# A change to a kernel

A Trainium2 kernel in raw Bass. Each change is traced through the code before it is run; then its result is given, and at the end why.

## The inputs

The reference program's inputs, by name, type and shape:

~~~text
L0_attn_x: float32 [8, 512, 128]
L0_attn_Wq: float32 [128, 128]
L0_attn_bq: float32 [128]
L0_attn_Wk: float32 [128, 128]
L0_attn_bk: float32 [128]
L0_attn_Wv: float32 [128, 128]
L0_attn_bv: float32 [128]
L0_attn_Wl: float32 [128, 128]
L0_attn_bl: float32 [128]
L0_attn_Wo: float32 [128, 128]
L0_attn_bo: float32 [128]
L0_ffn_w_router: float32 [128, 8]
L0_ffn_w1: float32 [8, 128, 512]
L0_ffn_b1: float32 [8, 512]
L0_ffn_w2: float32 [8, 512, 128]
L0_ffn_b2: float32 [8, 128]
L1_attn_W_in: float32 [128, 512]
L1_attn_W_conv: float32 [256, 1, 3]
L1_attn_W_xproj: float32 [256, 96]
L1_attn_W_dt: float32 [64, 256]
L1_attn_b_dt: float32 [256]
L1_attn_W_out: float32 [256, 128]
L1_attn_ln_g: float32 [256]
L1_attn_ln_b: float32 [256]
L1_ffn_router_w: float32 [128, 16]
L1_ffn_gate_w: float32 [16, 128, 64]
L1_ffn_up_w: float32 [16, 128, 64]
L1_ffn_down_w: float32 [16, 64, 128]
L1_ffn_shared_gate_w: float32 [128, 128]
L1_ffn_shared_up_w: float32 [128, 128]
L1_ffn_shared_down_w: float32 [128, 128]
~~~

## The kernel

This version passes the check below. Parts that the changes do not touch are left out, as marked.

~~~python
from contextlib import ExitStack
import concourse.bass as bass
from concourse import mybir
ALU = mybir.AluOpType
ACT = mybir.ActivationFunctionType
F32 = mybir.dt.float32
F32R = mybir.dt.float32r
BF16 = mybir.dt.bfloat16
I32 = mybir.dt.int32
AX_X = mybir.AxisListType.X
P = 128
B, T, E = 8, 512, 128
TILES = T // P
NE0, HID = 8, 512
HC = HID // P
NE1, FE = 16, 64
PAIRS = NE1 // 2
H, HD = 16, 8
HG = 4
DI, DS, DTR = 256, 16, 64
DC = DI // P
EPS = 1e-5
BIG = 1e30
RSQRT_MAGIC = float(0x5F3759DF)
V_B1, V_B2 = 0, 32
V_BQ, V_BK, V_BV, V_BL = 40, 41, 42, 43
V_BDT, V_G, V_B = 44, 46, 48
NVEC = 50
N_ROWS, N_WEIGHTS = 9, 19
PHASES = ("moe0", "attn", "moe0", "moe1", "ssm", "moe1")
class Chain:
    def __init__(self, eng, sem, per):
        self.eng, self.sem, self.per, self.k, self.base = eng, sem, per, 0, 0
    def begin(self, n):
        self.base, self.k = n * self.per, 0
    def __call__(self, ins):
        self.k += 1
        ins.then_inc(self.sem, 1)
        self.eng.wait_ge(self.sem, self.base + self.k)
    def end(self):
        assert self.k == self.per, (self.k, self.per)
def build(nc, a, out, phases=PHASES):
    nc.disable_value_cache = True
    with ExitStack() as ctx:
        def sb(name, shape, dt=F32):
            return ctx.enter_context(nc.sbuf_tensor(name, shape, dt))
        def sem(name):
            return ctx.enter_context(nc.semaphore(name))
        bank = [ctx.enter_context(nc.psum_tensor(f"bank{i}", [P, 512], F32)) for i in range(8)]
# ... lines 50 to 86 left out
        def new_phase():
            mem["part"].close()
            mem["phase"].close()
            mem["now"] = "phase"
        def new_part():
            mem["part"].close()
            mem["now"] = "part"
        def view(rows, cols, dt=F32):
            mem["count"] += 1
            return mem[mem["now"]].enter_context(nc.sbuf_tensor(f"shared{mem['count']}", [rows, cols], dt))[:, :]
# ... lines 97 to 105 left out
        LN_STEPS = 14
        def x_of(b):
            return x_res[:, bass.ds(b * TILES, TILES), :]
        def need(eng, semaphore, value):
            if not isinstance(value, int) or value > 0:
                eng.wait_ge(semaphore, value)
        def prior(b):
            return b - 1 if isinstance(b, int) else (b * (B - 3) + 1) // (B - 2)
        def flat(v):
            return v.rearrange("p a b -> p (a b)")
        def rsqrt(chain, v):
            chain(nc.vector.tensor_scalar(rs_t[:].bitcast(I32), v.bitcast(I32), 1, None, ALU.arith_shift_right))
            chain(nc.vector.tensor_scalar(rs_y[:].bitcast(I32), rs_t[:].bitcast(I32), -1.0, RSQRT_MAGIC, ALU.mult, ALU.add))
            for _ in range(3):
                chain(nc.vector.tensor_tensor(rs_t[:], rs_y[:], rs_y[:], ALU.mult))
                chain(nc.vector.scalar_tensor_tensor(out=rs_t[:], in0=rs_t[:], scalar=-0.5, in1=v, op0=ALU.mult, op1=ALU.mult))
                chain(nc.vector.scalar_tensor_tensor(out=rs_y[:], in0=rs_t[:], scalar=1.5, in1=rs_y[:], op0=ALU.add, op1=ALU.mult))
        def norm_a(v, f, b):
            chain = Chain(v, ln_chain, LN_STEPS)
            chain.begin(f)
            x = x_of(b)
            need(v, xn_ready, f)
            if isinstance(f, int):
                need(v, x_upd, f - B + 1)
                if f == 1:
                    v.wait_ge(x_rest, 16)
            for i in range(TILES):
                last = nc.vector.bn_stats(stats[:, i, :], x[:, i, :])
            chain(last)
            nc.vector.nop(nofuse=True)
            for i in range(TILES):
                last = nc.vector.bn_aggr(mv[:, i, :], stats[:, i, :])
            chain(last)
            chain(nc.vector.tensor_scalar(var[:], mv[:, :, 1], EPS, None, ALU.add))
            return chain
        def norm_b(chain):
            rsqrt(chain, var[:])
            chain.end()
        def norm_c(v, f, b):
            x = x_of(b)
            need(v, xnT_ps, f)
            for i in range(TILES):
                last = nc.vector.tensor_scalar(xn[:, i, :], x[:, i, :], mv[:, i, 0:1], rs_y[:, i:i + 1], ALU.subtract, ALU.mult)
            last.then_inc(xn_ready, 1)
        def norm_dve(v, f, b):
            norm_b(norm_a(v, f, b))
            norm_c(v, f, b)
        def norm_pe(f):
            need(nc.tensor, xn_ready, f + 1)
            need(nc.tensor, xnT_ready, f)
            for i in range(TILES):
                last = nc.tensor.transpose(bank[7][:, i * P:(i + 1) * P], xn[:, i, :], ident[:])
            last.then_inc(xnT_ps, 1)
        def norm_act(f, par):
            nc.scalar.wait_ge(xnT_ps, f + 1)
            nc.scalar.copy(xnT[par][:], bank[7][:]).then_inc(xnT_ready, 1)
        def after_phases(eng, n):
            if n:
                eng.wait_ge(x_upd, B * n)
        def sequences(eng, body, c0=0):
            body(c0, 0, True, False)
            with eng.Fori(0, (B - 2) // 2) as i:
                body(2 * i + (c0 + 1), 1, False, False)
                body(2 * i + (c0 + 2), 0, False, False)
            body(c0 + B - 1, 1, False, True)
        def load_weights(q):
            r1 = lambda v: v.rearrange("(o n) -> o n", o=1)
# ... lines 173 to 190 left out
        def moe_phase(n, kind):
            ne = NE0 if kind == 0 else NE1
            c0 = B * phases[:n].count(phases[n])
            f0 = B * n - c0
            names = ("xh_ready", "xl_ready", "w_hi", "w_lo", "hh_ready", "hl_ready", "hp_ready",
                     "lg_ready", "z_ready", "th_ready", "coef_ready", "ct_ps", "ct_sb", "row_loaded", "bc_ready", "bc_half",
# ... lines 197 to 202 left out
            IT = PAIRS + 1
# ... lines 204 to 214 left out
            else:
                silu = [view(P, T) for _ in range(2)]
                gh, gl = (view(P, 2 * IT * P, F32R).rearrange("p (k j m) -> p k j m", k=2, j=IT) for _ in range(2))
            wr = wr0 if kind == 0 else wr1
            RT_STEPS = 18
            ROW_DMAS = 1 if kind == 0 else 2
            wide = lambda m: m[:].unsqueeze(2).to_broadcast([P, TILES, ne])
            def router_pe(b, par):
                nc.tensor.wait_ge(xnT_ready, f0 + b + 1)
                need(nc.tensor, s["ct_sb"], b)
                if not isinstance(b, int) or b > 1:
                    nc.tensor.wait_ge(x_upd, f0 + b - 1)
                for i in range(TILES):
                    last = nc.tensor.matmul(bank[6][:, i * ne:(i + 1) * ne], xnT[par][:, i * P:(i + 1) * P], wr[:, 0:ne],
                                            start=True, stop=True)
                last.then_inc(s["lg_ready"], 1)
            def coef_pe(b):
                nc.tensor.wait_ge(s["coef_ready"], b + 1)
                for i in range(TILES):
                    last = nc.tensor.transpose(bank[6][0:ne, i * P:(i + 1) * P], coef[:, i, 0:ne], ident[:])
                last.then_inc(s["ct_ps"], 1)
            def router_act(b):
                nc.scalar.wait_ge(s["z_ready"], b + 1)
                nc.scalar.activation(rt_th[:, :, 0:ne], lg[:, :, 0:ne], ACT.Tanh, scale=0.5).then_inc(s["th_ready"], 1)
            def coef_act(b):
                nc.scalar.wait_ge(s["ct_ps"], b + 1)
                need(nc.scalar, s["row_loaded"], 16 * ROW_DMAS * b)
                nc.scalar.copy(coefT[0:ne, :], bank[6][0:ne, :]).then_inc(s["ct_sb"], 1)
            z, q, r, sel, th = (m[:, :, 0:ne] for m in (lg, rt_a, rt_b, rt_c, rt_th))
            def router_a(v, b):
                chain = Chain(v, s["rt_chain"], RT_STEPS)
                chain.begin(b)
                ps = bank[6][:, 0:TILES * ne].rearrange("p (i e) -> p i e", i=TILES)
                v.wait_ge(s["lg_ready"], b + 1)
                need(v, s["coef_ready"], b)
                chain(nc.vector.tensor_reduce(rt_m[:], ps, AX_X, ALU.max))
                nc.vector.tensor_tensor(z, ps, wide(rt_m), ALU.subtract).then_inc(s["z_ready"], 1)
                v.wait_ge(s["z_ready"], b + 1)
                chain(nc.vector.tensor_scalar(q, z, 0.0, None, ALU.is_equal))
                chain(nc.vector.tensor_tensor(q, q, first[:, :, 0:ne], ALU.mult))
                chain(nc.vector.tensor_reduce(rt_n[:], q, AX_X, ALU.max))
                chain(nc.vector.tensor_tensor(sel, q, wide(rt_n), ALU.is_equal))
                return chain
            def router_b(chain):
                chain(nc.vector.scalar_tensor_tensor(out=r, in0=sel, scalar=-BIG, in1=z, op0=ALU.mult, op1=ALU.add))
                chain(nc.vector.tensor_reduce(rt_m[:], r, AX_X, ALU.max))
                chain(nc.vector.tensor_tensor(q, r, wide(rt_m), ALU.is_equal))
                chain(nc.vector.tensor_tensor(q, q, first[:, :, 0:ne], ALU.mult))
                chain(nc.vector.tensor_reduce(rt_n[:], q, AX_X, ALU.max))
                chain(nc.vector.tensor_tensor(q, q, wide(rt_n), ALU.is_equal))
                chain(nc.vector.tensor_tensor(sel, q, sel, ALU.add))
            def router_c(v, b, chain):
                v.wait_ge(s["th_ready"], b + 1)
                chain(nc.vector.tensor_scalar(r, th, -1.0, 1.0, ALU.mult, ALU.add))
                chain(nc.vector.reciprocal(r, r))
                chain(nc.vector.scalar_tensor_tensor(out=r, in0=th, scalar=1.0, in1=r, op0=ALU.add, op1=ALU.mult))
                chain(nc.vector.tensor_reduce(rt_n[:], r, AX_X, ALU.add))
                chain(nc.vector.reciprocal(rt_m[:], rt_n[:]))
                chain(nc.vector.tensor_tensor(r, r, sel, ALU.mult))
                chain.end()
                need(v, s["ct_ps"], b)
                nc.vector.scalar_tensor_tensor(out=coef[:, :, 0:ne], in0=r, scalar=0.5, in1=wide(rt_m), op0=ALU.mult,
                                               op1=ALU.mult).then_inc(s["coef_ready"], 1)
            def router_dve(v, b):
                chain = router_a(v, b)
                router_b(chain)
                router_c(v, b, chain)
            def row_sp(b, par, first_, last_):
                nc.sync.wait_ge(s["ct_sb"], b + 1)
                need(nc.sync, s["bc_ready"], 8 * b)
                for k in range(ROW_DMAS):
                    nc.sync.dma_start(row[0:1, 8 * k:8 * k + 8, :], coefT[k:ne:ROW_DMAS, :]).then_inc(s["row_loaded"], 16)
# ... lines 287 to 295 left out
            def back_pe(b, par):
                nc.tensor.wait_ge(s["ct_sb"], b + 1)
                if kind == 0:
                    nc.tensor.wait_ge(s["mixed"], (NE0 - 1) * (b + 1))
                else:
                    nc.tensor.wait_ge(s["acc_ready"], b + 1)
                for i in range(TILES):
                    last = nc.tensor.transpose(bank[6][:, i * P:(i + 1) * P], acc[par][:, i * P:(i + 1) * P], ident[:])
                last.then_inc(s["back_ready"], 1)
            def back_dve(v, b):
                v.wait_ge(s["back_ready"], b + 1)
                nc.vector.tensor_tensor(flat(x_of(b % B)), bank[6][:], flat(x_of(b % B)), ALU.add).then_inc(x_upd, 1)
            more = n + 1 < len(phases)
            def hi_lo(out_bank, w_hi, w_lo, x_hi, x_lo, start, stop):
                nc.tensor.matmul(out_bank, w_hi, x_hi, start=start, stop=False)
                nc.tensor.matmul(out_bank, w_hi, x_lo, start=False, stop=False)
                return nc.tensor.matmul(out_bank, w_lo, x_hi, start=False, stop=stop)
            def xh_act(b, par):
                nc.scalar.wait_ge(xnT_ready, f0 + b + 1)
                nc.scalar.copy(xh[par][:], xnT[par][:]).then_inc(s["xh_ready"], 1)
            def xl_dve(v, b, par):
                v.wait_ge(s["xh_ready"], b + 1)
                nc.vector.tensor_tensor(xl[par][:], xnT[par][:], xh[par][:], ALU.subtract).then_inc(s["xl_ready"], 1)
            CH = NE0 * HC
            LAG = HC - 1
            def load0(e):
                need(nc.sync, s["w_lo"], NE0 * occ + e - 1)
                nc.sync.dma_start(staged[e % 2][:, 0, :], a["L0_ffn_w1"][e]).then_inc(w_staged[e % 2], 16)
                nc.sync.dma_start(staged[e % 2][:, 1, :].rearrange("p (c o) -> p c o", o=E),
                                  a["L0_ffn_w2"][e].rearrange("(c p) o -> p c o", p=P)).then_inc(w_staged[e % 2], 16)
            def w_hi_act(e):
                nc.scalar.wait_ge(w_staged[e % 2], 32 * (occ * NE0 // 2 + e // 2 + 1))
                nc.scalar.copy(wh[:, e, :, :], staged[e % 2][:]).then_inc(s["w_hi"], 1)
            def w_lo_dve(v, e):
                v.wait_ge(s["w_hi"], NE0 * occ + e + 1)
                nc.vector.tensor_tensor(wl_[:, e, :, :], staged[e % 2][:], wh[:, e, :, :], ALU.subtract).then_inc(s["w_lo"], 1)
            def up0(b, par, k, first_):
                e, c = k // HC, k % HC
                if k == 0:
                    nc.tensor.wait_ge(s["xl_ready"], b + 1)
                if first_ and c == 0:
                    nc.tensor.wait_ge(s["w_lo"], NE0 * occ + e + 1)
                need(nc.tensor, s["act_done"], CH * b + k - 3)
                cols = slice(c * P, (c + 1) * P)
                hi_lo(bank[k % 4][:], wh[:, e, 0, cols], wl_[:, e, 0, cols], xh[par][:], xl[par][:], True, True).then_inc(s["up_ready"], 1)
            def down0(b, k):
                e, c = k // HC, k % HC
                if c < HC - 1:
                    nc.tensor.wait_ge(s["hl_ready"], (HC - 1) * (NE0 * b + e) + c + 1)
                else:
                    nc.tensor.wait_ge(s["hp_ready"], NE0 * b + e + 1)
                if c == 0:
                    need(nc.tensor, s["y_used"], NE0 * b + e - 1)
                cols = slice(c * P, (c + 1) * P)
                hi_lo(bank[4 + e % 2][:], wh[:, e, 1, cols], wl_[:, e, 1, cols], hh[c][:], hl[c][:], c == 0,
                      c == HC - 1).then_inc(s["down_done"], 1)
            def gelu0(b, k):
                e, c = k // HC, k % HC
                nc.scalar.wait_ge(s["up_ready"], CH * b + k + 1)
                if c < HC - 1:
                    need(nc.scalar, s["hl_ready"], (HC - 1) * (NE0 * b + e - 1) + c + 1)
                else:
                    need(nc.scalar, s["hp_ready"], NE0 * b + e)
                nc.scalar.activation(hid[c][:], bank[k % 4][:], ACT.Gelu_apprx_tanh,
                                     bias=vecs[:, V_B1 + k:V_B1 + k + 1]).then_inc(s["act_done"], 1)
                nc.scalar.wait_ge(s["act_done"], CH * b + k + 1)
                need(nc.scalar, s["down_done"], CH * b + k - 3)
                nc.scalar.copy(hh[c][:], hid[c][:]).then_inc(s["hh_ready"], 1)
            def hl_dve(v, b, k):
                e, c = k // HC, k % HC
                v.wait_ge(s["hh_ready"], CH * b + k + 1)
                nc.vector.tensor_tensor(hl[c][:], hid[c][:], hh[c][:], ALU.subtract).then_inc(s["hl_ready"], 1)
            def split_pool(b, e):
                c = HC - 1
                nc.gpsimd.wait_ge(s["hh_ready"], CH * b + HC * (e + 1))
                nc.gpsimd.tensor_tensor(hl[c][:], hid[c][:], hh[c][:], ALU.subtract).then_inc(s["hp_ready"], 1)
            def combine0(v, b, par, e):
                v.wait_ge(s["down_done"], CH * b + HC * (e + 1))
                v.wait_ge(s["bc_ready"], NE0 * b + e + 1)
                into = acc[par] if e == 0 else tmp[e % 2]
                if e:
                    need(v, s["mixed"], (NE0 - 1) * b + (e - 2 if e > 2 else 1 - e))
                nc.vector.scalar_tensor_tensor(out=into[:], in0=bank[4 + e % 2][:], scalar=vecs[:, V_B2 + e:V_B2 + e + 1],
                                               in1=coefB[:, e, :], op0=ALU.add, op1=ALU.mult).then_inc(s["y_used"], 1)
            def mix_pool(b, par, e):
                nc.gpsimd.wait_ge(s["y_used"], NE0 * b + e + 1)
                if e > 1:
                    nc.gpsimd.wait_ge(s["mixed"], (NE0 - 1) * b + e - 1)
                nc.gpsimd.tensor_tensor(acc[par][:], tmp[e % 2][:], acc[par][:], ALU.add).then_inc(s["mixed"], 1)
            def pe0(b, par, first_, last_):
                for k in range(CH):
                    up0(b, par, k, first_)
                    if k >= LAG:
                        down0(b, k - LAG)
                    elif not first_:
                        down0(b - 1, CH - LAG + k)
                    if k == 10 and not first_:
                        back_pe(b - 1, 1 - par)
                    if k == 19 and (more or not last_):
                        norm_pe(f0 + b + 1)
                    if k == 22 and not last_:
                        router_pe(b + 1, 1 - par)
                    if k == 29 and not last_:
                        coef_pe(b + 1)
            def act0(b, par, first_, last_):
                for k in range(CH):
                    if first_ and k % HC == 1 and k // HC + 2 < NE0:
                        w_hi_act(k // HC + 2)
                    gelu0(b, k)
                    if k == 20 and (more or not last_):
                        norm_act(f0 + b + 1, 1 - par)
                    if k == 21 and not last_:
                        xh_act(b + 1, 1 - par)
                    if k == 24 and not last_:
                        router_act(b + 1)
                    if k == 30 and not last_:
                        coef_act(b + 1)
            def dve0(v, b, par, first_, last_):
                for k in range(CH):
                    e, c = k // HC, k % HC
                    if c < HC - 1:
                        hl_dve(v, b, k)
                    if first_ and c == 2 and e + 2 < NE0:
                        w_lo_dve(v, e + 2)
                    if c == 2 and (e or not first_):
                        combine0(v, *((b, par, e - 1) if e else (b - 1, 1 - par, NE0 - 1)))
                    if k == 12 and not first_:
                        back_dve(v, b - 1)
                    if more or not last_:
                        if k == 13:
                            norm = norm_a(v, f0 + b + 1, (b + 1) % B)
                        if k == 15:
                            norm_b(norm)
                        if k == 16:
                            norm_c(v, f0 + b + 1, (b + 1) % B)
                    if not last_:
                        if k == 22:
                            xl_dve(v, b + 1, 1 - par)
                        if k == 24:
                            router = router_a(v, b + 1)
                        if k == 25:
                            router_b(router)
                        if k == 27:
                            router_c(v, b + 1, router)
            def pool0(b, par, first_, last_):
                nc.gpsimd.wait_ge(s["row_loaded"], 16 * (b + 1))
                for e in range(NE0):
                    need(nc.gpsimd, s["y_used"], NE0 * (b - 1) + e + 1)
                    nc.gpsimd.nop(nofuse=True)
                    nc.gpsimd.partition_broadcast(coefB[:, e, :], row[0:1, e, :]).then_inc(s["bc_ready"], 1)
                    split_pool(b, e)
                    if e != 1 and (e or not first_):
                        mix_pool(*((b, par, e - 1) if e else (b - 1, 1 - par, NE0 - 1)))
            def sync0(b, par, first_, last_):
                if first_:
                    load0(2)
                    load0(3)
                row_sp(b, par, first_, last_)
                if first_:
                    for e in range(4, NE0):
                        load0(e)
                    if n == 0:
                        load_weights(nc.sync)
            SPLITS = ((0, 2), (2, IT))
            def g_hi_act():
                for k, (j0, j1) in enumerate(SPLITS):
                    nc.scalar.copy(gh[:, :, j0:j1, :], gate_up[:, :, j0:j1, :]).then_inc(s["w_hi"], 1)
            def g_lo_dve(v, k):
                j0, j1 = SPLITS[k]
                v.wait_ge(s["w_hi"], 2 * occ + k + 1)
                nc.vector.tensor_tensor(gl[:, :, j0:j1, :], gate_up[:, :, j0:j1, :], gh[:, :, j0:j1, :],
                                        ALU.subtract).then_inc(s["w_lo"], 1)
            def up1(b, par, j, first_):
                q = (par + j) % 2
                if j == 0:
                    nc.tensor.wait_ge(s["xl_ready"], b + 1)
                if first_ and j in (0, 2):
                    nc.tensor.wait_ge(s["w_lo"], 2 * occ + j // 2 + 1)
                need(nc.tensor, s["gated"], IT * b + j - 1)
                hi_lo(bank[2 * q][:], gh[:, 0, j, :], gl[:, 0, j, :], xh[par][:], xl[par][:], True, True)
                hi_lo(bank[2 * q + 1][:], gh[:, 1, j, :], gl[:, 1, j, :], xh[par][:], xl[par][:], True, True).then_inc(s["up_ready"], 1)
            def down1(b, par, j):
                if j == 0:
                    nc.tensor.wait_ge(s["gated"], IT * b + 1)
                    need(nc.tensor, s["acc_ready"], b - 1 if c0 else prior(b))
                else:
                    nc.tensor.wait_ge(s["hid_ready"], PAIRS * b + j)
                w = sh_d[:] if j == 0 else down_w[:, j - 1, :]
                nc.tensor.matmul(bank[4 + par][:], w, hid[j % 3][:], start=(j == 0), stop=(j == IT - 1)).then_inc(s["down_done"], 1)
            def silu1(b, par, j):
                q = (par + j) % 2
                nc.scalar.wait_ge(s["up_ready"], IT * b + j + 1)
                nc.scalar.activation(silu[q][:], bank[2 * q][:], ACT.Silu).then_inc(s["act_done"], 1)
            def gate1(v, b, par, j):
                q = (par + j) % 2
                v.wait_ge(s["act_done"], IT * b + j + 1)
                if j == 0:
                    need(v, s["down_done"], IT * b + j - 2)
                    nc.vector.scalar_tensor_tensor(out=hid[0][:], in0=silu[q][:], scalar=0.5, in1=bank[2 * q + 1][:],
                                                   op0=ALU.mult, op1=ALU.mult).then_inc(s["gated"], 1)
                    return
                need(v, s["hid_ready"], PAIRS * b + (j - 2 if j > 2 else 1 - j))
                nc.vector.tensor_tensor(tmp[q][:], silu[q][:], bank[2 * q + 1][:], ALU.mult).then_inc(s["gated"], 1)
                v.wait_ge(s["gated"], IT * b + j + 1)
                v.wait_ge(s["bc_ready"], PAIRS * b + j)
                need(v, s["down_done"], IT * b + j - 2)
                nc.vector.tensor_tensor(hid[j % 3][:], tmp[q][:], coefB[:, j - 1, :], ALU.mult).then_inc(s["hid_ready"], 1)
            def sum1(v, b, par):
                v.wait_ge(s["down_done"], IT * (b + 1))
                nc.vector.tensor_copy(acc[par][:], bank[4 + par][:]).then_inc(s["acc_ready"], 1)
            def pe1(b, par, first_, last_):
                for j in range(IT):
                    up1(b, par, j, first_)
                    if j >= 2:
                        down1(b, par, j - 2)
                    elif not first_:
                        down1(b - 1, 1 - par, IT - 2 + j)
                    if j == 2 and not first_:
                        back_pe(b - 1, 1 - par)
                    if j == 3 and (more or not last_):
                        norm_pe(f0 + b + 1)
                    if j == 4 and not last_:
                        router_pe(b + 1, 1 - par)
                    if j == 7 and not last_:
                        coef_pe(b + 1)
            def act1(b, par, first_, last_):
                for j in range(IT):
                    silu1(b, par, j)
                    if j == 3 and (more or not last_):
                        norm_act(f0 + b + 1, 1 - par)
                        if not last_:
                            xh_act(b + 1, 1 - par)
                    if j == 4 and not last_:
                        router_act(b + 1)
                    if j == 7 and not last_:
                        coef_act(b + 1)
            def dve1(v, b, par, first_, last_):
                for j in range(IT):
                    gate1(v, b, par, j)
                    if j == 1 and not first_:
                        sum1(v, b - 1, 1 - par)
                    if j == 3 and not first_:
                        back_dve(v, b - 1)
                    if more or not last_:
                        if j == 0:
                            norm = norm_a(v, f0 + b + 1, (b + 1) % B)
                        if j == 1:
                            norm_b(norm)
                        if j == 2:
                            norm_c(v, f0 + b + 1, (b + 1) % B)
                    if not last_:
                        if j == 4:
                            router = router_a(v, b + 1)
                        if j == 5:
                            router_b(router)
                        if j == 6:
                            router_c(v, b + 1, router)
                        if j == 7:
                            xl_dve(v, b + 1, 1 - par)
            def tensor(t):
                after_phases(t, n)
                if kind == 1:
                    t.wait_ge(w_loaded, 16 * N_WEIGHTS)
                router_pe(c0, 0)
                coef_pe(c0)
                sequences(t, pe0 if kind == 0 else pe1, c0)
                if kind == 0:
                    for k in range(LAG):
                        down0(c0 + B - 1, CH - LAG + k)
                else:
                    down1(c0 + B - 1, 1, IT - 2)
                    down1(c0 + B - 1, 1, IT - 1)
                back_pe(c0 + B - 1, 1)
            def scalar(c):
                after_phases(c, n)
                xh_act(c0, 0)
                if kind == 0:
                    w_hi_act(0)
                    w_hi_act(1)
                else:
                    c.wait_ge(w_loaded, 16 * N_WEIGHTS)
                    g_hi_act()
                router_act(c0)
                coef_act(c0)
                sequences(c, act0 if kind == 0 else act1, c0)
            def vector(v):
                after_phases(v, n)
                xl_dve(v, c0, 0)
                if kind == 0:
                    w_lo_dve(v, 0)
                    w_lo_dve(v, 1)
                else:
                    g_lo_dve(v, 0)
                    g_lo_dve(v, 1)
                router_dve(v, c0)
                sequences(v, lambda b, par, f, l: (dve0 if kind == 0 else dve1)(v, b, par, f, l), c0)
                if kind == 0:
                    combine0(v, c0 + B - 1, 1, NE0 - 1)
                else:
                    sum1(v, c0 + B - 1, 1)
                back_dve(v, c0 + B - 1)
            def gpsimd(g):
                after_phases(g, n)
                sequences(g, pool0 if kind == 0 else pool1, c0)
                if kind == 0:
                    mix_pool(c0 + B - 1, 1, NE0 - 1)
            def sync(q):
                if kind == 0:
                    load0(0)
                    load0(1)
                if n == 0:
                    q.dma_start(x_res[:, TILES:, :], xv[:, TILES:, :]).then_inc(x_rest, 16)
                after_phases(q, n)
                sequences(q, sync0 if kind == 0 else row_sp, c0)
            return {"tensor": tensor, "scalar": scalar, "vector": vector, "gpsimd": gpsimd, "sync": sync}
        def attn_phase(n):
            f0 = B * n
            names = ("q_ps", "kk_ps", "vv_ps", "k_ps", "v_ps", "q_sb", "kk_sb", "vv_sb", "k_sb", "v_sb", "q_split", "k_split",
                     "q_chain", "k_chain", "zeroed", "m_consts", "qk_ones", "v9_ready", "mx_ready", "mx_read", "m_chain",
                     "m_split", "mT_ps", "mT_sb", "st_ready", "exp_done", "av_done", "o_sb", "oT_ps", "o_tok", "o_chain",
                     "otT_ps", "ot_sb", "z_ready", "x_bo")
            s = {k: sem(f"p{n}_{k}") for k in names}
            saved = {c: sem(f"p{n}_{c}_saved") for c in "qk"}
            ld = [[sem(f"p{n}_qk_loaded{i}{g}") for g in range(H // HG)] for i in range(2)]
            m_ld = [[sem(f"p{n}_m_loaded{i}{g}") for g in range(H // HG)] for i in range(2)]
            new_phase()
            qa = [view(P, H * T, BF16).rearrange("p (h t) -> p h t", h=H) for _ in range(2)]
            ka = [view(P, H * T, BF16).rearrange("p (h t) -> p h t", h=H) for _ in range(2)]
            v_all = view(P, B * TILES * H * (HD + 1)).rearrange("p (n h d) -> p n h d", h=H, d=HD + 1)
            v9 = [view(P, TILES * H * (HD + 1)).rearrange("p (n h d) -> p n h d", h=H, d=HD + 1) for _ in range(2)]
            new_part()
            q_sb, kk_sb, vv_sb, k_sb = (view(P, T) for _ in range(4))
            rest = {"q": view(P, T), "k": view(P, T)}
            parts = {c: [view(P, 3 * T, BF16).rearrange("p (j t) -> p j t", j=3) for _ in range(2)] for c in "qk"}
            new_part()
            probs = [view(P, HG * T).rearrange("p (h t) -> p h t", h=HG) for _ in range(2)]
            o_sb = view(P, T)
            o_tok = view(P, T).rearrange("p (i e) -> p i e", i=TILES)
            ot_sb = view(P, T)
            xbo = view(P, T)
            mneg = view(P, TILES * H).rearrange("p (i h) -> p i h", i=TILES)
            mrest = view(P, TILES * HG).rearrange("p (i h) -> p i h", i=TILES)
            mparts = view(P, TILES * 3 * HG, BF16).rearrange("p (i j h) -> p i j h", i=TILES, j=3)
            rec = view(P, TILES * HG).rearrange("p (i h) -> p i h", i=TILES)
            mT = [[view(3 * HG, T, BF16) for _ in range(H // HG)] for _ in range(2)]
            zero3, ones3 = view(3, T, BF16), view(3, T, BF16)
            scratch = {c: nc.dram_tensor(f"p{n}_{c}_parts", (B, 3, P, T), BF16, kind="Internal").ap() for c in "qk"}
            scale = float(HD) ** -0.5
            STEPS = (H // HG) * TILES
            def pe_a(b, par, first_, last_):
                x = xnT[par][:]
                nc.tensor.wait_ge(xnT_ready, f0 + b + 1)
                for i, (w, ps, sb_) in enumerate(((wq_p[:], "q_ps", "q_sb"), (wk[:], "kk_ps", "kk_sb"), (wv[:], "vv_ps", "vv_sb"))):
                    need(nc.tensor, s[sb_], b)
                    nc.tensor.matmul(bank[i][:], w, x, start=True, stop=True).then_inc(s[ps], 1)
                nc.tensor.wait_ge(s["kk_sb"], b + 1)
                need(nc.tensor, s["k_sb"], b)
                nc.tensor.matmul(bank[3][:], wl_p[:], kk_sb[:], start=True, stop=True).then_inc(s["k_ps"], 1)
                nc.tensor.wait_ge(s["vv_sb"], b + 1)
                need(nc.tensor, s["v_sb"], b)
                for i in range(TILES):
                    last = nc.tensor.matmul(bank[4][:, i * P:(i + 1) * P], vv_sb[:, i * P:(i + 1) * P], wl[:], start=True, stop=True)
                last.then_inc(s["v_ps"], 1)
                if not last_:
                    norm_pe(f0 + b + 1)
            def act_a(b, par, first_, last_):
                def biased(i, ps, dst, at, done, free, count):
                    nc.scalar.wait_ge(s[ps], b + 1)
                    need(nc.scalar, s[free], count)
                    nc.scalar.activation(dst[:], bank[i][:], ACT.Identity, bias=vecs[:, at:at + 1]).then_inc(s[done], 1)
                biased(1, "kk_ps", kk_sb, V_BK, "kk_sb", "k_ps", b)
                biased(2, "vv_ps", vv_sb, V_BV, "vv_sb", "v_ps", b)
                biased(0, "q_ps", q_sb, V_BQ, "q_sb", "q_split", b)
                biased(3, "k_ps", k_sb, V_BL, "k_sb", "k_split", b)
                if not last_:
                    norm_act(f0 + b + 1, 1 - par)
            def split(eng, c, src, b, par):
                eng.wait_ge(s[c + "_sb"], b + 1)
                need(eng, saved[c], 16 * b)
                chain = Chain(eng, s[c + "_chain"], 3)
                chain.begin(b)
                p_, r = parts[c][par], rest[c]
                eng.nop(nofuse=True)
                chain(eng.tensor_copy(p_[:, 0, :], src[:]))
                chain(eng.tensor_tensor(r[:], src[:], p_[:, 0, :], ALU.subtract))
                eng.nop(nofuse=True)
                chain(eng.tensor_copy(p_[:, 1, :], r[:]))
                chain.end()
                eng.tensor_tensor(p_[:, 2, :], r[:], p_[:, 1, :], ALU.subtract).then_inc(s[c + "_split"], 1)
            def dve_a(v, b, par, first_, last_):
                if not last_:
                    norm_dve(v, f0 + b + 1, b + 1)
                v.wait_ge(s["v_ps"], b + 1)
                nc.vector.tensor_tensor(
                    v_all[:, bass.ds(b * TILES, TILES), :, 0:HD], bank[4][:].rearrange("p (i h d) -> p i h d", i=TILES, d=HD),
                    bl_bc[:].rearrange("p (h d) -> p h d", d=HD).unsqueeze(1).to_broadcast([P, TILES, H, HD]),
                    ALU.add).then_inc(s["v_sb"], 1)
                need(v, s["q_split"], b)
                split(nc.vector, "q", q_sb, b, par)
            def pool_a(b, par, first_, last_):
                need(nc.gpsimd, s["k_split"], b)
                split(nc.gpsimd, "k", k_sb, b, par)
            def sp_a(b, par, first_, last_):
                for c in "qk":
                    nc.sync.wait_ge(s[c + "_split"], b + 1)
                    nc.sync.dma_start(scratch[c][bass.ds(b, 1)].rearrange("o j p t -> p (o j) t"), parts[c][par][:]).then_inc(saved[c], 16)
            NLD = 7
            M0, M1 = 6 * HD, 6 * HD + 3
            GB = H // HG
            def load(b, par, g):
                q, k = (scratch[c][bass.ds(b, 1)].rearrange("o j (d h) t -> (o j d) h t", h=H)[:, g * HG:(g + 1) * HG, :] for c in "qk")
                hs = slice(g * HG, (g + 1) * HG)
                for r, j, w in ((0, 0, 3), (3, 1, 2), (5, 2, 1)):
                    src = q[j * HD:(j + 1) * HD].unsqueeze(0).to_broadcast([w, HD, HG, T])
                    nc.sync.dma_start(qa[par][r * HD:(r + w) * HD, hs, :], src).then_inc(ld[par][g], 16)
                for r, j, w in ((0, 0, 3), (3, 0, 2), (5, 0, 1)):
                    nc.sync.dma_start(ka[par][r * HD:(r + w) * HD, hs, :], k[j * HD:(j + w) * HD]).then_inc(ld[par][g], 16)
                nc.sync.dma_start(qa[par][M0:M1, hs, :], zero3.unsqueeze(1).to_broadcast([3, HG, T])).then_inc(ld[par][g], 16)
            def max_pe(b, par, t):
                h, i = t // TILES, t % TILES
                if t % (HG * TILES) == 0:
                    nc.tensor.wait_ge(ld[par][h // HG], 16 * NLD * (b // 2 + 1))
                need(nc.tensor, s["mx_read"], H * TILES * b + t - 1)
                nc.tensor.matmul(bank[t % 2][:], qa[par][:, h, i * P:(i + 1) * P], ka[par][:, h, :], start=True, stop=True).then_inc(s["mx_ready"], 1)
            def max_dve(v, b, t):
                h, i = t // TILES, t % TILES
                v.wait_ge(s["mx_ready"], H * TILES * b + t + 1)
                nc.vector.tensor_reduce(mneg[:, i, h:h + 1], bank[t % 2][:], AX_X, ALU.max, negate=True).then_inc(s["mx_read"], 1)
            def msplit_dve(v, b, g):
                chain = Chain(v, s["m_chain"], 3)
                chain.begin(b * (H // HG) + g)
                v.wait_ge(s["mx_read"], H * TILES * b + HG * TILES * (g + 1))
                need(v, s["mT_ps"], b * (H // HG) + g)
                m = mneg[:, :, g * HG:(g + 1) * HG]
                chain(nc.vector.tensor_copy(mparts[:, :, 0, :], m))
                chain(nc.vector.tensor_tensor(mrest[:], m, mparts[:, :, 0, :], ALU.subtract))
                chain(nc.vector.tensor_copy(mparts[:, :, 1, :], mrest[:]))
                chain.end()
                nc.vector.tensor_tensor(mparts[:, :, 2, :], mrest[:], mparts[:, :, 1, :], ALU.subtract).then_inc(s["m_split"], 1)
            def mT_pe(b, g):
                nc.tensor.wait_ge(s["m_split"], b * GB + g + 1)
                for i in range(TILES):
                    last = nc.tensor.transpose(bank[7][:].bitcast(BF16)[0:3 * HG, i * P:(i + 1) * P],
                                               mparts[:, i, :, :].rearrange("p j h -> p (j h)"), identb[:])
                last.then_inc(s["mT_ps"], 1)
            def mT_act(b, par, g):
                nc.scalar.wait_ge(s["mT_ps"], b * GB + g + 1)
                nc.scalar.copy(mT[par][g][:], bank[7][:].bitcast(BF16)[0:3 * HG, 0:T]).then_inc(s["mT_sb"], 1)
            def m_sp(b, par, g):
                nc.sync.wait_ge(s["mT_sb"], b * GB + g + 1)
                nc.sync.dma_start(qa[par][M0:M1, g * HG:(g + 1) * HG, :], mT[par][g][:]).then_inc(m_ld[par][g], 16)
            def st_pe(b, par, st, hh):
                g, kt = st // TILES, st % TILES
                t = HG * st + hh
                if kt == 0 and hh == 0:
                    nc.tensor.wait_ge(m_ld[par][g], 16 * ((b // 2) + 1))
                need(nc.tensor, s["exp_done"], H * TILES * b + t - 3)
                nc.tensor.matmul(bank[2 + t % 4][:], ka[par][:, g * HG + hh, kt * P:(kt + 1) * P], qa[par][:, g * HG + hh, :],
                                 start=True, stop=True).then_inc(s["st_ready"], 1)
            def exp_act(b, st, hh):
                t = HG * st + hh
                if hh == 0:
                    need(nc.scalar, s["av_done"], STEPS * b + st - 1)
                nc.scalar.wait_ge(s["st_ready"], H * TILES * b + t + 1)
                nc.scalar.activation(probs[st % 2][:, hh, :], bank[2 + t % 4][:], ACT.Exp, scale=scale).then_inc(s["exp_done"], 1)
            def av_pe(b, par, st):
                g, kt = st // TILES, st % TILES
                nc.tensor.wait_ge(s["exp_done"], H * TILES * b + HG * (st + 1))
                if st == 0:
                    nc.tensor.wait_ge(s["v9_ready"], b + 1)
                if kt == 0:
                    need(nc.tensor, s["o_sb"], GB * b + g)
                for hh in range(HG):
                    last = nc.tensor.matmul(bank[6][32 * hh:32 * hh + HD + 1, :], v9[par][:, kt, g * HG + hh, :], probs[st % 2][:, hh, :],
                                            start=(kt == 0), stop=(kt == TILES - 1))
                last.then_inc(s["av_done"], 1)
            def o_act(b, g):
                nc.scalar.wait_ge(s["av_done"], STEPS * b + TILES * (g + 1))
                need(nc.scalar, s["oT_ps"], GB * b + g)
                nc.scalar.copy(o_sb[:], bank[6][:]).then_inc(s["o_sb"], 1)
            def o_pe(b, g):
                nc.tensor.wait_ge(s["o_sb"], GB * b + g + 1)
                for i in range(TILES):
                    last = nc.tensor.transpose(bank[7][:, i * P:(i + 1) * P], o_sb[:, i * P:(i + 1) * P], ident[:])
                last.then_inc(s["oT_ps"], 1)
            def o_dve(v, b, g):
                v.wait_ge(s["oT_ps"], GB * b + g + 1)
                if g == 0:
                    need(v, s["otT_ps"], b)
                o = bank[7][:].rearrange("p (i h c) -> p i h c", i=TILES, h=HG)
                need(v, s["o_tok"], GB * b + g)
                nc.vector.reciprocal(rec[:], o[:, :, :, HD]).then_inc(s["o_chain"], 1)
                v.wait_ge(s["o_chain"], GB * b + g + 1)
                nc.vector.tensor_tensor(
                    o_tok[:, :, g * HG * HD:(g + 1) * HG * HD].rearrange("p i (h d) -> p i h d", h=HG), o[:, :, :, 0:HD],
                    rec[:].unsqueeze(3).to_broadcast([P, TILES, HG, HD]), ALU.mult).then_inc(s["o_tok"], 1)
            def ot_pe(b):
                nc.tensor.wait_ge(s["o_tok"], GB * (b + 1))
                for i in range(TILES):
                    last = nc.tensor.transpose(bank[7][:, i * P:(i + 1) * P], o_tok[:, i, :], ident[:])
                last.then_inc(s["otT_ps"], 1)
            def ot_act(b):
                nc.scalar.wait_ge(s["otT_ps"], b + 1)
                nc.scalar.copy(ot_sb[:], bank[7][:]).then_inc(s["ot_sb"], 1)
            def z_pe(b):
                nc.tensor.wait_ge(s["ot_sb"], b + 1)
                for i in range(TILES):
                    last = nc.tensor.matmul(bank[7][:, i * P:(i + 1) * P], ot_sb[:, i * P:(i + 1) * P], wo[:], start=True, stop=True)
                last.then_inc(s["z_ready"], 1)
            def xbo_pool(b):
                need(nc.gpsimd, x_upd, f0 + b)
                nc.gpsimd.tensor_tensor(xbo[:], flat(x_of(b)), flat(bo_bc[:]), ALU.add).then_inc(s["x_bo"], 1)
            def z_dve(v, b):
                v.wait_ge(s["z_ready"], b + 1)
                v.wait_ge(s["x_bo"], b + 1)
                nc.vector.tensor_tensor(flat(x_of(b)), bank[7][:], xbo[:], ALU.add).then_inc(x_upd, 1)
            def pe_b(b, par, first_, last_):
                for st in range(STEPS):
# ... lines 814 to 818 left out
                    if st:
                        av_pe(b, par, st - 1)
                    elif not first_:
                        av_pe(b - 1, 1 - par, STEPS - 1)
                    for hh in range(2, HG):
# ... lines 824 to 826 left out
                    if st == 0:
                        need(nc.tensor, s["o_tok"], GB * b - 1)
                        nc.tensor.wait_ge(s["mT_sb"], GB * b + GB - 1)
                        mT_pe(b, GB - 1)
                    elif kt == 0 and not last_:
                        if g == 1:
                            need(nc.tensor, x_upd, f0 + b)
# ... lines 834 to 837 left out
                    if st == 1 and not first_:
                        nc.tensor.wait_ge(s["mT_sb"], GB * b + GB)
                        o_pe(b - 1, GB - 1)
                    elif st > 1 and kt == 1:
                        if last_:
                            nc.tensor.wait_ge(x_upd, f0 + b)
# ... lines 844 to 851 left out
            def act_b(b, par, first_, last_):
                for st in range(STEPS):
                    g, kt = st // TILES, st % TILES
                    for hh in range(HG):
                        exp_act(b, st, hh)
                        if hh == 1 and kt == 0:
                            if st:
                                o_act(b, g - 1)
                            elif not first_:
                                o_act(b - 1, GB - 1)
                    if kt == 0:
                        if st == 0:
                            mT_act(b, par, GB - 1)
                        elif not last_:
                            mT_act(b + 1, 1 - par, g - 1)
                    if st == 2 and not first_:
                        ot_act(b - 1)
            def dve_b(v, b, par, first_, last_):
                for st in range(STEPS):
# ... lines 871 to 876 left out
                    if kt == 1:
                        if st > 1:
                            o_dve(v, b, g - 1)
                        elif not first_:
                            o_dve(v, b - 1, GB - 1)
                    if st == 3 and not first_:
# ... lines 883 to 892 left out
            def pool_b(b, par, first_, last_):
                need(nc.gpsimd, s["av_done"], STEPS * prior(b))
                nc.gpsimd.nop(nofuse=True)
                nc.gpsimd.tensor_copy(v9[par][:].rearrange("p n h d -> p (n h d)"),
                                      v_all[:, bass.ds(b * TILES, TILES), :, :].rearrange("p n h d -> p (n h d)")).then_inc(s["v9_ready"], 1)
                xbo_pool(b)
            def tensor(t):
                after_phases(t, n)
                t.wait_ge(w_loaded, 16 * N_WEIGHTS)
                t.wait_ge(tables_ready, 2)
                sequences(t, pe_a)
                nc.tensor.wait_ge(s["k_sb"], B)
                nc.tensor.wait_ge(s["q_sb"], B)
                nc.tensor.wait_ge(s["vv_sb"], B)
                nc.tensor.wait_ge(s["v_sb"], B)
                nc.tensor.wait_ge(s["zeroed"], 6)
                nc.tensor.wait_ge(s["qk_ones"], 32)
                nc.tensor.wait_ge(xnT_ready, f0 + B)
                for t_ in range(H * TILES):
                    max_pe(0, 0, t_)
                    if t_ % (HG * TILES) == HG * TILES - 1 and t_ < H * TILES - 1:
                        need(nc.tensor, s["mT_sb"], t_ // (HG * TILES))
                        mT_pe(0, t_ // (HG * TILES))
                sequences(t, pe_b)
                av_pe(B - 1, 1, STEPS - 1)
                nc.tensor.wait_ge(s["o_tok"], GB * B - 1)
                o_pe(B - 1, GB - 1)
                ot_pe(B - 1)
                for g in range(GB):
                    nc.tensor.wait_ge(ld[0][g], 16 * NLD * (B // 2 + 1))
                z_pe(B - 1)
                norm_pe(f0 + B)
# ... lines 925 to 960 left out
            def gpsimd(g):
                g.wait_ge(w_loaded, 16 * N_WEIGHTS)
                g.partition_broadcast(bl_bc[:], bl_bc[0:1, :])
                for i in range(TILES):
                    last = g.partition_broadcast(bo_bc[:, TILES - 1 - i, :], bo_bc[0:1, 0, :])
                for w, w_p in ((wq, wq_p), (wl, wl_p)):
                    last = g.tensor_copy(w_p[:].rearrange("p (d h) -> p d h", d=HD), w[:].rearrange("p (h d) -> p d h", d=HD))
                last.then_inc(tables_ready, 1)
                after_phases(g, n)
                for m in (qa[1], ka[1]):
                    nc.gpsimd.memset(m[:], 0.0).then_inc(s["zeroed"], 1)
                sequences(g, pool_a)
                nc.gpsimd.wait_ge(s["v_sb"], B)
                nc.gpsimd.wait_ge(s["q_split"], B)
                for c_ in "qk":
                    nc.gpsimd.wait_ge(saved[c_], 16 * B)
                sequences(g, pool_b)
# ... lines 978 to 1094 left out
            def mean_pe(b, par):
                nc.tensor.wait_ge(s["dsum"], b + 1)
                nc.tensor.matmul(bank[4 + par][0:1, :], w_x[:, 0, DTR + 2 * DS:], dsum_t[par][:], start=True, stop=True).then_inc(s["dm_ps"], 1)
# ... lines 1098 to 1114 left out
            def decay_act(b, par):
                nc.scalar.wait_ge(s["dm_ps"], b + 1)
                nc.scalar.activation(decays[0:1, bass.ds(b, 1), :], bank[4 + par][0:1, :], ACT.Exp, scale=-1.0).then_inc(s["decay"], 1)
# ... lines 1118 to 1151 left out
            def dve_4b(v, b, par):
                for c in range(DC):
                    v.wait_ge(s["yg"], DC * b + c + 1)
                    need(v, s["z_ready"], prior(b))
                    nc.vector.tensor_tensor(yz[par][c][:], yg[c][:], z_all[:, c, bass.ds(b, 1), :].rearrange("p o t -> p (o t)"),
                                            ALU.mult).then_inc(s["yz"], 1)
            def dve_4c(v, b, par):
                v.wait_ge(s["z_ready"], b + 1)
                nc.vector.tensor_tensor(flat(x_of(b)), bank[2 + par][:], flat(x_of(b)), ALU.add).then_inc(x_upd, 1)
            def dve_4(v, b, par, first_, last_):
                if not last_:
                    dve_4a(v, b + 1)
                dve_4b(v, b, par)
                if not first_:
                    dve_4c(v, b - 1, 1 - par)
# ... lines 1167 to 1182 left out
            def act_4(b, par, first_, last_):
                nc.scalar.wait_ge(s["ynT_ps"], b + 1)
                for c in range(DC):
                    need(nc.scalar, s["yz"], DC * (b - 1) + c + 1)
                    nc.scalar.activation(yg[c][:], bank[par][:], ACT.Identity, bias=vecs[:, V_B + c:V_B + c + 1],
                                         scale=vecs[:, V_G + c:V_G + c + 1]).then_inc(s["yg"], 1)
            def tensor(t):
                after_phases(t, n)
                t.wait_ge(w_loaded, 16 * N_WEIGHTS)
                sequences(t, pe_1)
                nc.tensor.wait_ge(s["dtlo_sb"], B)
                nc.tensor.wait_ge(s["z_act"], DC * B)
                nc.tensor.wait_ge(s["bs"], B)
                sequences(t, pe_2)
                mean_pe(B - 1, 1)
                for i in range(TILES):
                    last = nc.tensor.transpose(bank[6][0:B, i * P:(i + 1) * P], bs_all[:, i, :], ident[:])
                last.then_inc(s["bs_ps"], 1)
                nc.tensor.wait_ge(s["scanned"], 1)
                for i in range(TILES):
                    last = nc.tensor.transpose(bank[6][:, i * B:(i + 1) * B], state8[:, i * P:(i + 1) * P], ident[0:B, 0:B])
                last.then_inc(s["s_ps"], 1)
                sequences(t, pe_4)
                z_pe4(B - 1, 1)
                norm_pe(f0 + B)
# ... lines 1208 to 1243 left out
            def gpsimd(g):
                pass
            def sync(q):
                q.wait_ge(s["decay"], B)
                q.dma_start(decay8[:], decays[0:1, :, :]).then_inc(s["decay_rows"], 16)
# ... lines 1249 to 1295 left out
        def _(c):
            c.wait_ge(vecs_ps, 1)
            nc.scalar.copy(vecs[:], bank[0][:, 0:NVEC]).then_inc(vecs_ready, 1)
            norm_act(0, 0)
            for p in plan:
                p["scalar"](c)
# ... lines 1302 to 1318 left out
_INS = ['L0_attn_x', 'L0_attn_Wq', 'L0_attn_bq', 'L0_attn_Wk', 'L0_attn_bk', 'L0_attn_Wv', 'L0_attn_bv', 'L0_attn_Wl',
# ... lines 1320 to 1323 left out
def kernel(**inputs):
# ... lines 1325 to 1330 left out
    for name in _INS:
        v = _np.ascontiguousarray(inputs[name])
        arrays[f"in_{name}"] = v
        aps[name] = nc.dram_tensor(f"in_{name}", v.shape, _mybir.dt.from_np(v.dtype), kind="ExternalInput").ap()
    out = nc.dram_tensor("out_x", (B, T, E), F32, kind="ExternalOutput").ap()
# ... lines 1336 to 1339 left out
~~~

## The check

Each version is built for the chip and then run in the instruction-level simulator with its race detector on. The run must end, and the outputs must be finite and agree with the reference within bounds. A version can fail by a data race, a semaphore race, a deadlock, NaN or inf, wrong values, a read of memory that it has not written, or a refusal by the build. The simulator fills memory that was never written with NaN and refuses most reads of bytes that still belong to an earlier tile.

## Change 1, to the kernel above

~~~diff
--- before.py
+++ after.py
@@ -496,6 +496,8 @@
                     return
                 need(v, s["hid_ready"], PAIRS * b + (j - 2 if j > 2 else 1 - j))
                 nc.vector.tensor_tensor(tmp[q][:], silu[q][:], bank[2 * q + 1][:], ALU.mult).then_inc(s["gated"], 1)
+            def weigh1(v, b, par, j):
+                q = (par + j) % 2
                 v.wait_ge(s["gated"], IT * b + j + 1)
                 v.wait_ge(s["bc_ready"], PAIRS * b + j)
                 need(v, s["down_done"], IT * b + j - 2)
@@ -510,13 +512,13 @@
                         down1(b, par, j - 2)
                     elif not first_:
                         down1(b - 1, 1 - par, IT - 2 + j)
-                    if j == 2 and not first_:
+                    if j == 3 and not first_:
                         back_pe(b - 1, 1 - par)
                     if j == 3 and (more or not last_):
                         norm_pe(f0 + b + 1)
                     if j == 4 and not last_:
                         router_pe(b + 1, 1 - par)
-                    if j == 7 and not last_:
+                    if j == 8 and not last_:
                         coef_pe(b + 1)
             def act1(b, par, first_, last_):
                 for j in range(IT):
@@ -525,33 +527,36 @@
                         norm_act(f0 + b + 1, 1 - par)
                         if not last_:
                             xh_act(b + 1, 1 - par)
-                    if j == 4 and not last_:
+                    if j == 5 and not last_:
                         router_act(b + 1)
-                    if j == 7 and not last_:
+                    if j == 8 and not last_:
                         coef_act(b + 1)
             def dve1(v, b, par, first_, last_):
                 for j in range(IT):
                     gate1(v, b, par, j)
-                    if j == 1 and not first_:
+                    if j > 1:
+                        weigh1(v, b, par, j - 1)
+                    elif j == 0 and not first_:
+                        weigh1(v, b - 1, 1 - par, IT - 1)
+                    if j == 2 and not first_:
                         sum1(v, b - 1, 1 - par)
-                    if j == 3 and not first_:
+                    if j == 4 and not first_:
                         back_dve(v, b - 1)
                     if more or not last_:
                         if j == 0:
                             norm = norm_a(v, f0 + b + 1, (b + 1) % B)
                         if j == 1:
                             norm_b(norm)
-                        if j == 2:
                             norm_c(v, f0 + b + 1, (b + 1) % B)
                     if not last_:
                         if j == 4:
+                            xl_dve(v, b + 1, 1 - par)
+                        if j == 5:
                             router = router_a(v, b + 1)
-                        if j == 5:
+                        if j == 6:
                             router_b(router)
-                        if j == 6:
+                        if j == 7:
                             router_c(v, b + 1, router)
-                        if j == 7:
-                            xl_dve(v, b + 1, 1 - par)
             def tensor(t):
                 after_phases(t, n)
                 if kind == 1:
@@ -592,6 +597,7 @@
                 if kind == 0:
                     combine0(v, c0 + B - 1, 1, NE0 - 1)
                 else:
+                    weigh1(v, c0 + B - 1, 1, IT - 1)
                     sum1(v, c0 + B - 1, 1)
                 back_dve(v, c0 + B - 1)
             def gpsimd(g):
~~~

### Trace

1. The diff, hunk by hunk.
 - `gate1` splits: the `tmp[q]` product stays, while `weigh1` takes the `coefB` multiply. Touches `tmp`, `hid`, `gated`, `bc_ready`, `down_done`, `hid_ready`.
 - `pe1`: `back_pe(b-1)` moves from j=2 to 3 and `coef_pe(b+1)` from 7 to 8 (bank 6, `acc_ready`, `ct_ps`).
 - `act1`: `router_act` moves from j=4 to 5 (`rt_th`) and `coef_act` from 7 to 8 (`coefT`, `ct_sb`).
 - `dve1`: weigh j-1 follows gate j, and weigh 8 goes to slot 0 of the next b. `sum1` moves 1 to 2, `back_dve` 3 to 4, `norm_c` 2 to 1, `xl_dve` 7 to 4, and the router from 4/5/6 to 5/6/7.
 - Tail: `weigh1(v, c0 + B - 1, 1, IT - 1)` before `sum1`.

2. Coverage of the weighs, with IT=9 and PAIRS=8. Slots 2 to 8 give weighs 1 to 7. Slot 0 of the next sequence gives 8, and after the last sequence the tail gives it. Slot 1 gives none. A first sequence skips slot 0, whose predecessor was finished by the tail or does not exist. Each sequence makes 8 `hid_ready` increments in ascending order, so the counts still name the same products.

3. Can a gate overwrite a `tmp` still to be weighed? Gate (b,j) writes `tmp[(par+j)%2]`; the last reader is weigh j-2. At j=3 the wait is 8b+1, and weigh 1 was issued in slot 2. At j=8 it is 8b+6, and weigh 6 was in slot 7. At j=1 it is 8b, which includes weigh (b-1,8), issued in slot 0. That one matters: with the parity flipped, gate (b,1) writes exactly the tmp that weigh (b-1,8) reads. At j=2 it is 8b-1, weigh (b-1,7). Every needed increment is issued before its wait, so there is neither overwrite nor self-deadlock.

4. Read-after-write in weigh: `v.wait_ge(s["gated"], IT * b + j + 1)` names gate j. Gate j+1, already issued, also increments `gated`. Can it meet the count first? Both increments come from VectorE, whose queue the Trainium skill (PSUM page) describes as strict FIFO, with the increment on the engine instruction firing at completion. The skill warns that a same-engine dependency needs a semaphore; this wait supplies it, and gate j's increment precedes gate j+1's. The operands are two SBUF tiles, unchanged.

5. `hid` reuse across three slots. Gate (b,0) writes `hid[0]` after `down_done` 9b-2, which is down (b-1,6), its last reader. Weigh (b-1,8) now comes after that gate but writes `hid[2]`, waiting for 9(b-1)+6, down (b-1,5). Weigh (b,1) waits 9b-1, down (b-1,7), before writing `hid[1]`. Weigh (b,2) waits 9b, down (b-1,8), before replacing `hid[2]`. Readers: down (b-1,8) waits `hid_ready` 8b, down (b,0) waits `gated` 9b+1. All match.

6. Cycle test at the start of sequence b. PE slot 0: up 0 needs `gated` 9b-1, then down (b-1,7) needs weigh 7 from DVE slot 8. PE slot 1: up 1 needs 9b, then down (b-1,8) needs weigh (b-1,8). That weigh stands behind gate (b,0), which needs only silu 0, thus up 0, already issued. No cycle.

7. Does the later `sum1` block down (b,0)? With c0=0 the threshold is `prior(b)`: `prior(1)` = (5+1)//6 = 1, so in sequence 1 down (1,0) needs `sum1(0)` itself. PE order in slot 2 is up 2, then down 0. DVE order is gate 2 (needs up 2), weigh 1 (needs `down_done` 8), `sum1(0)` (needs `down_done` 9, down (0,8) in PE slot 1). None needs down (1,0), so `acc_ready` becomes 1. `prior(2)` = 1 and `prior(6)` = 5 demand sum b-2. The second occurrence uses b-1, again sum b-2, which frees `bank[4+par]`.

8. The middle of a sequence. PE slot 3: up 3 needs gate 1; down 1 needs weigh 1 from DVE slot 2; `back_pe(b-1)` needs `acc_ready` b from the same slot; `norm_pe` needs `norm_c` from slot 1. PE slot 4: up 4, down 2 (weigh 2, DVE slot 3), `router_pe` needs `x_upd` f0+b from `back_dve(b-1)` in DVE slot 4. Before it stand gate 4, whose up 4 is issued earlier on PE, and weigh 3, which needs down 0. `back_ready` comes from PE slot 3. Closed.

9. Could `back_pe(b-1)` overwrite bank 6 while `coef_act(b)` reads it? Its own wait, `s["ct_sb"]` at (b-1)+1 = b, names only `coef_act(b-1)`. `coef_act(b)` now follows silu (b-1,8), so gate (b-1,8) no longer proves it finished. The next ACT instruction is silu (b,0); the skill calls ACT strict FIFO. Its `act_done` releases gate (b,0), whose `gated` 9b+1 is awaited by up (b,2), ahead of `back_pe` in PE slot 3. Moreover `acc_ready` b comes after gate (b,2). The read is ordered before the write.

10. Remaining bank 6 users: `router_pe(b+1)` follows `back_dve(b-1)` by `x_upd`; `router_a` in slot 5 waits `lg_ready`; `coef_pe(b+1)` in PE slot 8 waits `coef_ready` b+2 from DVE slot 7. There `router_c` waits `ct_ps` b+1, so coef has been transposed before it is rewritten. `coef_act` waits `ct_ps` and `row_loaded` 32(b+1). No overlap.

11. Does the router hold up its own gates? In DVE slot 5 gate 5 needs silu 5, and on ACT silu 5 precedes `router_act`; `z_ready` is raised right after by `router_a`. Gate 6 then needs silu 6 behind `router_act`, whose `z_ready` already came. On ACT slot 8, silu 8 precedes `coef_act`, and up 8 precedes `coef_pe`. No cycle. Only gates and weighs lie between the router parts; they leave `rt_m`, `rt_n` and the chain counter alone.

12. Moved `norm_c`: all of `norm_b` goes through the chain, so `rs_y` is complete. `need(v, xnT_ps, f)` protects `xn` from the prior transpose. The x rows are b+1, guarded by `after_phases`, or row block 0 in the last sequence, guarded by `x_upd` f-B+1 in `norm_a`, and far from `back_dve(b-1)`.

13. Moved `xl_dve(b+1)` in slot 4 writes `xl[1-par]`, last read by ups of b-1. It waits `xh_ready` b+2; ACT raises that after silu (b,3) saw `up_ready` 9b+4, and matmuls complete in order, so those reads are over. ACT's `norm_act` and `xh_act` in slot 3 need `norm_pe`, PE slot 3, which needs nothing from DVE slot 4.

14. `pool1` is partly left out, so its release wait for `coefB` is not visible. The reader's completion signal is still `hid_ready` with unchanged counts. Weigh (b-1,8) comes at DVE slot 0, before weigh (b,1) asks for `bc_ready` 8b+1, so a wait on that count closes without a cycle.

15. Tail: weigh 8 releases the last down, that releases `sum1`, that `back_pe`, that `back_dve`. In the second occurrence b=8 starts with `hid_ready` 64 and `down_done` 72, satisfying gate 1 (64) and gate 0 (70).

16. Weighing: no printed line gives a cycle, an early overwrite or a stale read. The riskiest new access is gate (b,1) writing the `tmp` that the deferred weigh (b-1,8) reads. It is closed by `need(v, s["hid_ready"], PAIRS * b + (j - 2 if j > 2 else 1 - j))`, with value 8b. The unseen `pool1` wait is the residual doubt. The forecast is a pass.

Verdict before the run: it passes the check (chance of passing: 90 in 100).

### Result

The version passed the check.

## Why change 1 passed

A near version deadlocked:

~~~text
DeadlockException: Deadlock detected!
simulate(): machine quiescent with 45 timeline(s) still parked — deadlock:
  core 0 I-12326: parked on SemWait { wait: SyncWait { sync_type: semaphore, id: 204, ant_name: Some("moe1_z_ready"), wait_mode: sem_ge_imm, wait_value: Some(2), wait_reg: None }, receive_overhead_ns: 8 }
  core 0 I-21430: parked on SemWait { wait: SyncWait { sync_type: semaphore, id: 213, ant_name: Some("moe1_act_done"), wait_mode: sem_ge_imm, wait_value: Some(6), wait_reg: None }, receive_overhead_ns: 11 }
[cut]
~~~

From that version to this one:

~~~diff
--- before.py
+++ after.py
@@ -528,5 +528,5 @@
                         if not last_:
                             xh_act(b + 1, 1 - par)
-                    if j == 4 and not last_:
+                    if j == 5 and not last_:
                         router_act(b + 1)
                     if j == 8 and not last_:
~~~

The easiest place to break was the new order of router and gates. In `dve1` slot 5, `gate1` runs first and waits `act_done` at `IT * b + j + 1`. Only then does `router_a(v, b + 1)` raise `z_ready`. ACT must therefore issue silu 5 before it blocks on `z_ready`. `if j == 5 and not last_:` before `router_act(b + 1)` does that, because `silu1(b, par, j)` stands first in each slot.

The near version called `router_act` at j=4. At b=0 it waits `z_ready` at 2, with silu 5 behind it. DVE's gate 5 waits `act_done` at 9*0+5+1 = 6, which silu 5 would raise, and `router_a` stands behind gate 5. The message shows these two waits: I-12326 on `moe1_z_ready` at 2 and I-21430 on `moe1_act_done` at 6.

The rule comes from the code and the message: each engine meets its waits in program order, so neither wait can be met.

The deferred weigh also holds. Gate (b,1) overwrites the `tmp` that weigh (b-1,8) reads, and `need(v, s["hid_ready"], PAIRS * b + (j - 2 if j > 2 else 1 - j))` gives 8b, raised in slot 0.

The chip behaviour of this version is not run.

The trace in hindsight. The forecast was right. Step 11 decided it: "silu 5 precedes `router_act`" is the order the near version broke, though step 16 ranked the `tmp` overwrite as the riskiest.
Step 6 is false in "which needs only silu 0". Gate (b,0) also waits `down_done` at 9b-2, which is down (b-1,6), as step 5 says. That down is issued in PE slot 8 of b-1, before up (b,0), so the absence of a cycle stands.
Step 14 rests on the left-out lines of `pool1`. The pass settles that doubt, and the residual one in step 16, for the simulator only.

To carry over. When a producer such as `router_a` moves behind a later gate on one engine, check that the waiting instruction on the other engine also moves behind whatever that gate needs from it.
